# A change to a kernel

A Trainium2 kernel in raw Bass. Each change is traced through the code before it is run; then its result is given, and at the end why.

## The inputs

From the reference program:

~~~python
kernel_name = 'mk_decoder_postln_d2_seqx_r8_2d2056'
~~~

The reference program's inputs, by name, type and shape:

~~~text
x: float32 [2, 512, 128]
ctx_768: float32 [2, 77, 96]
mask_BxS_bf1: bool [2, 512]
mask_BxS2_bf1: bool [2, 77]
L0_attn_w_attn: float32 [128, 384]
L0_attn_w_proj: float32 [128, 128]
L0_xattn_Wq: float32 [128, 128]
L0_xattn_Wk: float32 [96, 128]
L0_xattn_Wv: float32 [96, 128]
L0_xattn_W_film_in: float32 [128, 256]
L0_xattn_b_film_in: float32 [256]
L0_xattn_W_film_out: float32 [128, 256]
L0_xattn_b_film_out: float32 [256]
L0_xattn_g_norm_in: float32 [128]
L0_xattn_b_norm_in: float32 [128]
L0_xattn_g_norm_out: float32 [128]
L0_xattn_b_norm_out: float32 [128]
L0_xattn_g_ffn: float32 [128]
L0_xattn_b_ffn: float32 [128]
L0_xattn_W1: float32 [128, 512]
L0_xattn_b1: float32 [512]
L0_xattn_W2: float32 [512, 128]
L0_xattn_b2: float32 [128]
L0_xattn_log_dt: float32 [128]
L0_xattn_A_re: float32 [128, 64]
L0_xattn_A_im: float32 [128, 64]
L0_xattn_C_re: float32 [128, 64]
L0_xattn_C_im: float32 [128, 64]
L0_xattn_D_skip: float32 [128]
L0_xattn_mod_gate: float32 []
L0_ffn_sim_matrix: float32 [128, 16]
L0_ffn_gates: float32 [16]
L0_ffn_q_proj: float32 [16, 128, 64]
L0_ffn_k_proj: float32 [16, 128, 64]
L0_ffn_v_proj: float32 [16, 128, 64]
L0_ffn_o_proj: float32 [16, 64, 128]
L1_attn_Wq: float32 [64, 128]
L1_attn_Wk: float32 [64, 128]
L1_attn_Wv: float32 [64, 128]
L1_attn_Qc: float32 [8, 64, 64]
L1_attn_Vc: float32 [8, 64, 128]
L1_attn_Wa_w: float32 [512, 128]
L1_attn_Wa_b: float32 [512]
L1_attn_Wo: float32 [128, 1024]
L1_attn_gamma: float32 [128]
L1_attn_beta: float32 [128]
L1_xattn_Wq: float32 [128, 128]
L1_xattn_bq: float32 [128]
L1_xattn_Wk: float32 [96, 128]
L1_xattn_bk: float32 [128]
L1_xattn_Wv: float32 [96, 128]
L1_xattn_bv: float32 [128]
L1_xattn_Wo: float32 [128, 128]
L1_xattn_bo: float32 [128]
L1_ffn_Wg: float32 [128, 16]
L1_ffn_W1: float32 [16, 128, 256]
L1_ffn_b1: float32 [16, 256]
L1_ffn_W11: float32 [16, 128, 256]
L1_ffn_b11: float32 [16, 256]
L1_ffn_W2: float32 [16, 256, 128]
L1_ffn_b2: float32 [16, 128]
L1_ffn_Ws1: float32 [128, 512]
L1_ffn_bs1: float32 [512]
L1_ffn_Ws11: float32 [128, 512]
L1_ffn_bs11: float32 [512]
L1_ffn_Ws2: float32 [512, 128]
L1_ffn_bs2: float32 [128]
~~~

## The kernel

This version passes the check below. Parts that the changes do not touch are left out, as marked.

~~~python
from contextlib import ExitStack
import numpy as np
import concourse.bass as bass
from concourse import mybir
F32 = mybir.dt.float32
BF16 = mybir.dt.bfloat16
U8 = mybir.dt.uint8
U32 = mybir.dt.uint32
ALU = mybir.AluOpType
ACT = mybir.ActivationFunctionType
AX = mybir.AxisListType
P = 128
B, T, C = 2, 512, 128
NT = B * T // P
HT = NT // B
BANKS = 8
F32R = mybir.dt.float32r
VERY_LOW = -3.0e38
def spread(ap, axis, shape):
    return ap.unsqueeze(axis).broadcast_to(shape)
# ... lines 21 to 24 left out
        ins = pe.matmul(out, weights[w], data[d], start=(start and n == 0),
                        stop=(stop and n == 2), **kw)
# ... lines 27 to 33 left out
        self.eng, self.sem, self.n = eng, sem, start
    def mark(self, ins):
        ins.then_inc(self.sem, 1)
        self.n += 1
    def wait(self):
        self.eng.wait_ge(self.sem, self.n)
# ... lines 40 to 44 left out
        self.ps, self.filled, self.drained, self.use = ps, filled, drained, use
# ... lines 46 to 48 left out
    def ready(self, eng):
        eng.wait_ge(self.filled, self.use)
    def taken(self, eng):
        eng.wait_ge(self.drained, self.use)
class Ring:
    def __init__(self, core):
        self.core, self.uses = core, [0] * BANKS
# ... lines 56 to 68 left out
        self.filled = [self.sem(f"bank{k}_filled") for k in range(BANKS)]
        self.drained = [self.sem(f"bank{k}_drained") for k in range(BANKS)]
        self.ring = Ring(self)
# ... lines 72 to 78 left out
    def sem(self, name):
        return self.ctx.enter_context(self.nc.semaphore(name))
# ... lines 81 to 95 left out
        for group, dst, src in self.to_load:
# ... lines 97 to 104 left out
        self.core, self.at, self.end = core, at, end
# ... lines 106 to 112 left out
        self.core.tiles[name] = self(name, shape, dt)
# ... lines 114 to 116 left out
        self.core = core
# ... lines 118 to 127 left out
        self.core = core
# ... lines 129 to 137 left out
    def dve(self, dve, step, src, dst, eps=1e-5, ready=None):
        k = self.on_dve % 2
        self.on_dve += 1
        var, root, square = self.var[:, k], self.root[:, k], self.square[:, k]
        for i in range(HT):
            step.mark(dve.bn_stats(self.stats[:, k, i], src[:, i]))
        step.wait()
        for i in range(HT):
            step.mark(dve.bn_aggr(self.mean_var[:, k, i], self.stats[:, k, i]))
        step.wait()
        dve.tensor_scalar(var, self.mean_var[:, k, :, 1], eps, None, ALU.add).then_inc(self.variance_ready, 1)
        dve.wait_ge(self.root_ready, self.on_dve)
        step(dve.tensor_tensor(square, root, root, ALU.mult))
        step(dve.scalar_tensor_tensor(square, square, -0.5, var, ALU.mult, ALU.mult))
        step(dve.scalar_tensor_tensor(root, square, 1.5, root, ALU.add, ALU.mult))
        for i in range(HT):
            ins = dve.tensor_scalar(dst[:, i], src[:, i], self.mean_var[:, k, i, 0:1], root[:, i:i + 1],
                                    ALU.subtract, ALU.mult)
            if ready is None:
                step.mark(ins)
            else:
                ins.then_inc(ready, 1)
# ... lines 160 to 162 left out
    def act(self, act, step):
        k = self.on_act % 2
        self.on_act += 1
        act.wait_ge(self.variance_ready, self.on_act)
        step(act.activation(self.log[:, k], self.var[:, k], ACT.Ln))
        act.activation(self.root[:, k], self.log[:, k], ACT.Exp, scale=-0.5).then_inc(self.root_ready, 1)
# ... lines 169 to 173 left out
def load_all(core, x):
# ... lines 175 to 192 left out
    core.ident16, core.bias16 = (core.tile(n, [P, P], BF16) for n in ("ident16", "bias16"))
    core.size = core.tile("x_size", [P, NT + NE])
    core.gates = core.nc.dram_tensor("ea_gates", [NE, B, T], F32, kind="Internal").ap()
    core.rounded, core.w_split = core.sem("ea_operands_rounded"), core.sem("ea_weights_split")
    named = [p for p in plan if p[0] != "x"]
    for group, name, shape, dt, _ in named:
        if name in KEPT:
            core.resident(name, shape or list(io[name].shape), dt)
    core.experts_at = core.room("experts_room", EXPERTS_ROOM, core.experts)
    core.first_at = core.room("first_room", FIRST_ROOM, core.early)
    core.first = Region(core, core.first_at, core.first_at + FIRST_ROOM)
    for group, name, shape, dt, _ in named:
# ... lines 205 to 210 left out
    core.to_load_first = [p for p in plan if p[0] == "ssk"]
    core.to_load = [p for p in plan if p[0] != "ssk"]
def load_waves(core, waves, experts):
    io = core.io
    core.waves_to_load = send(core, [("kernel_dft", whole(waves.resident(n, [P, LT, T])), io[n].rearrange("(l p) f -> p l f", p=P))
                for n in ("cos_lag", "sin_lag")])
    experts.resident("w_qkv", list(io["w_qkv"].shape))
    experts.resident("w_o", [P, NE // 2, P])
    core.experts_to_load = send(core, [("ea", whole(core.tiles["w_qkv"]), io["w_qkv"]),
                ("ea", whole(core.tiles["w_o"]), io["w_o"].rearrange("(j e) d c -> (e d) j c", e=2))])
def whole(tile):
    return tile[tuple(slice(None) for _ in tile.shape)]
def late(core, plan, group, name, shape=None, dt=F32, src=None):
# ... lines 224 to 240 left out
    plan.append(("em", whole(core.tiles["em_causal"]), io["causal"]))
    core.slots = core.nc.dram_tensor("em_slots", [SLOTS * P, ROW], F32, kind="Internal").ap()
    core.results = core.nc.dram_tensor("em_results", [(2 * NT + SLOTS) * P, P], F32, kind="Internal").ap()
    core.pool_dma = [core.sem(f"em_pool_dma{n}_landed") for n in range(NT)]
# ... lines 245 to 250 left out
            plan.append(("em", core.tiles[name][:, units], io[name][:, units]))
# ... lines 252 to 254 left out
    for group, _, _ in plan:
        counts[group] = counts.get(group, 0) + 16
    for group, n in counts.items():
        core.loaded[group] = (core.sem(f"{group}_loaded"), n)
    return plan
def linear_attention(core, sb, kernel, x, out):
    H, D = 16, C // 16
    STRIPS, SH = 4, 4
    SW = P // STRIPS
    DIAG = SW + D
    def sem(name):
        return core.sem("lin_" + name)
# ... lines 267 to 270 left out
    qT = sb("lin_qT", [P, NT, P])
# ... lines 272 to 275 left out
    ones = sb("lin_ones", [P, P])
# ... lines 277 to 279 left out
    exp_of = sb("lin_exp_of", [P, 2, 512])
    relu_of = sb("lin_relu_of", [P, 2, 512])
    q_strip = sb("lin_q_strip", [P, 2, SH, P])
    scores = sb("lin_scores", [P, 2, STRIPS, SH, P])
# ... lines 284 to 286 left out
    features = []
# ... lines 288 to 300 left out
    for stage, g in order():
        plan += [f"{n[:2]}{g}{n[2:]}" if stage == "features" else f"{n}{g}" for n in stage_banks[stage]]
    ring = core.ring.plan(plan, range(STRIPS, BANKS - 1))
    running = core.bank[BANKS - 1][:, 0:2 * P]
    scored = core.banks[:, 0:STRIPS, :].rearrange("p r (j t) -> p r j t", j=SH)
# ... lines 306 to 312 stand in the diff
    scores_ready, scores_masked = sem("scores_ready"), sem("scores_masked")
# ... lines 314 to 318 left out
    def half(b):
        return slice(HT * b, HT * b + HT)
# ... lines 321 to 324 left out
    def tensor(pe):
        core.wait_loaded(pe, "x", "lin")
        def project_features(b):
# ... lines 328 to 337 left out
            for half in range(2):
                s = ring[f"ks{b}{half}"]
                s.claim(pe)
                for i in range(2):
                    ins = pe.matmul(s.ps[:, 2 * i * P:2 * (i + 1) * P], xT[:, 2 * half + i], w_attn[:, P:3 * P],
# ... lines 343 to 349 stand in the diff
            for r in range(STRIPS):
                pe.matmul(core.bank[r][:, :], kT[strip(r), g], q_strip[strip(r), g % 2], start=True,
                          stop=True).then_inc(scores_ready, 1)
        def gather(g):
# ... lines 354 to 356 left out
            if g == 0:
# ... lines 358 to 364 stand in the diff
                pe.matmul(running[:, 0:P], k_rows[:, g], v_diagonal(g), start=first, stop=False,
                          skip_group_check=True)
                pe.matmul(running[:, P:2 * P], k_rows[:, g], ones[:, :], start=False, stop=True,
# ... lines 368 to 390 left out
    def scalar(act):
        def features_of(b):
            s = ring[f"xT{b}"]
            s.ready(act)
            act.copy(xT[:, :], s.ps[:, :]).then_inc(s.drained, 1)
            if b == 0:
                load_exp_and_log(act)
            for n in range(4 * b, 4 * b + 4):
                name, _, _ = features[n]
# ... lines 400 to 406 stand in the diff
                w = 512 if name[1] != "s" else 2 * P
                act.activation(exp_of[:, n % 2, 0:w], src, ACT.Exp).then_inc(elu_exp, 1)
                ins = act.activation(relu_of[:, n % 2, 0:w], src, ACT.Relu)
                if name[1] != "s":
                    ins.then_inc(s.drained, 1)
                else:
                    ins.then_inc(k_rows_relu, 1)
                    act.wait_ge(pads_ready, 2)
                    g = HT * b + 2 * (int(name[3]))
                    for i in range(2):
                        ins = act.copy(v_diagonal(g + i),
                                       s.ps[:, (2 * i + 1) * P:(2 * i + 2) * P].rearrange(
# ... lines 419 to 425 stand in the diff
            pool.wait_ge(pads_ready, 2)
            pool.memset(diagonal(one_pad[:, :]), 1.0).then_inc(pads_ready, 1)
# ... lines 428 to 440 stand in the diff
            dve.tensor_reduce(strip_head[:, :], head_of[:, :].rearrange("p (r j) -> p j r", r=STRIPS), AX.X,
# ... lines 442 to 445 left out
            step.wait()
        def features_of(b):
            for n in range(4 * b, 4 * b + 4):
                name, dst, _ = features[n]
                dve.wait_ge(elu_exp, n + 1)
                if name[1] != "s":
                    ring[name].taken(dve)
                    w = 512
                else:
                    dve.wait_ge(k_rows_relu, 2 * b + n % 4 - 1)
# ... lines 456 to 462 stand in the diff
                ring[f"y{g - 2}"].ready(dve)
            dve.tensor_tensor(scores[:, g % 2].rearrange("p r j t -> p (r j) t"),
                              scored.rearrange("p r j t -> p (r j) t"),
                              spread(causal[:, :], 1, [P, H, P]), ALU.mult).then_inc(scores_masked, 1)
# ... lines 467 to 488 left out
        def norm(b):
# ... lines 490 to 493 left out
NMODE, HD2, G = 64, 32, 77
LA, LB = 32, 16
# ... lines 496 to 499 left out
class StateSpaceKernel:
    def __init__(self, core, region):
        def sb(name, shape, dt=F32):
            return region("ssk_" + name, shape, dt)
        def sem(name):
            return core.sem("ssk_" + name)
        self.core, self.t = core, core.tiles
        self.wave = [sb(f"near_wave{n}", [P, P, LB]) for n in range(2)]
        self.angle = sb("far_angle", [P, P, LA])
# ... lines 509 to 511 left out
        self.small = [sb(f"small{n}", [P, P]) for n in range(10)]
        self.round = sb("round", [P, 1])
        self.far = self.t["far"]
# ... lines 515 to 522 left out
        self.fractions, self.sines = sem("fractions"), sem("sines")
        self.sizes = sem("sizes")
        self.weights_ready = sem("weights_ready")
        self.near_done, self.far_done = core.sem("near_done"), core.sem("far_done")
        self.taps_out, self.taps_in = core.sem("taps_out"), core.sem("taps_in")
    def half(self, n):
        return slice(n * P // 2, (n + 1) * P // 2)
    def turn_of(self, which, n):
        return 2 * (which == "far") + n + 1
# ... lines 532 to 535 left out
        for group, dst, src in self.core.to_load_first:
# ... lines 537 to 544 left out
    def small_waves(self, act):
        small, turn = self.small, float(2 * np.pi)
# ... lines 547 to 552 left out
    def near_turns(self, act, n):
        act.wait_ge(self.turn_ready, 1)
        for b in range(LB):
            act.activation(self.wave[n][:, :, b], self.turn[:, :], ACT.Identity, scale=float(b),
                           bias=self.t["ssk_phase"][:, 1 + n:2 + n]).then_inc(self.angles, 1)
    def far_turns(self, act):
        for a in range(LA):
            act.activation(self.angle[:, :, a], self.turn[:, :], ACT.Identity, scale=float(LB * a),
                           bias=self.t["ssk_phase"][:, 0:1]).then_inc(self.angles, 1)
    def wholes(self, act, which, n):
        act.wait_ge(self.round_ready, 1)
        act.wait_ge(self.angles, LB * (n + 1) if which == "near" else 2 * LB + LA)
        if which == "far":
            act.wait_ge(self.fractions, self.turn_of("near", n))
        act.activation(self.whole[n], self.flat(which, n), ACT.Identity, bias=self.round[:, 0:1]
                       ).then_inc(self.whole_ready, 1)
    def fraction(self, dve, which, n):
        dve.wait_ge(self.whole_ready, self.turn_of(which, n))
# ... lines 571 to 573 left out
    def sine(self, act, which, n):
        x = self.flat(which, n)
        act.wait_ge(self.fractions, self.turn_of(which, n))
        act.activation(x, x, ACT.Sin, scale=-float(2 * np.pi)).then_inc(self.sines, 1)
    def near_sizes_of(self, act):
        act.wait_ge(self.z_ready, 1)
        for b in range(LB):
            act.activation(self.near[:, :, b], self.zr[:, :], ACT.Exp, scale=float(b)).then_inc(self.sizes, 1)
    def far_sizes_of(self, act, lags):
        act.wait_ge(self.fractions, self.turn_of("far", 1))
        for a in lags:
            act.activation(self.far[:, :, a], self.zr[:, :], ACT.Exp, scale=float(LB * a)
                           ).then_inc(self.sizes, 1)
    def turns(self, dve, step):
        are, aim = self.t["modes"][:, 0], self.t["modes"][:, 1]
        turn, small = self.turn[:, :], self.small
        self.core.wait_loaded(dve, "ssk")
        dve.wait_ge(self.dt_ready, 1)
        dve.tensor_tensor(self.zr[:, :], self.dt[:, :], are, ALU.mult).then_inc(self.z_ready, 1)
# ... lines 593 to 596 left out
        dve.tensor_tensor(small[1][:, :], turn, small[4][:, :], ALU.subtract).then_inc(self.small_fraction, 1)
    def steps_to_weights(self, dve, step):
# ... lines 599 to 601 left out
        th, sin, half, em, cm, re, im, nr, ni, q = (self.small[n][:, :] for n in (0, 2, 3, 4, 5, 6, 7, 8, 9, 1))
# ... lines 603 to 609 left out
        step(dve.tensor_tensor(nr, cre, re, ALU.mult))
        step(dve.tensor_tensor(q, cim, im, ALU.mult))
        step(dve.tensor_tensor(nr, nr, q, ALU.subtract))
# ... lines 613 to 625 stand in the diff
        dve.scalar_tensor_tensor(cm, cm, 2.0, re, ALU.mult, ALU.mult).then_inc(self.weights_ready, 1)
        step(dve.tensor_tensor(em, ni, are, ALU.mult))
# ... lines 628 to 634 stand in the diff
        pool.wait_ge(self.weights_ready, 2)
        pool.wait_ge(self.sines, self.turn_of("near", 1))
# ... lines 637 to 640 left out
        step.wait()
        for d in parts:
            w = [x[:, d] for x in self.wave]
            step.mark(pool.tensor_tensor(w[0], w[0], w[1], ALU.add))
        step.wait()
# ... lines 646 to 660 stand in the diff
                                self.near[:, 32 * j + d], start=True, stop=True, skip_group_check=True)
# ... lines 662 to 671 left out
def cross_attention_ssm(core, x, x_ready, out):
    nc = core.nc
    t = core.tiles
    H = 4
    sb, late = core.first, core.tail
    def sem(name):
        return core.sem("xa_" + name)
    ident = t["ident"]
    rows = {n: t["rows"][:, a:b] for n, (a, b) in core.rows.items()}
    bias = {n: t["cols"][:, a:b] for n, (a, b) in core.cols.items()}
    xT = sb("xa_xT", [P, HT, P])
# ... lines 683 to 689 stand in the diff
    left = sb("xa_left", [P, 2, H, G])
    top = sb("xa_top", [P, 2, 4, H, 8])
    prob = sb("xa_prob", [P, 2, H, G])
    total = sb("xa_total", [P, 2, H])
# ... lines 694 to 699 stand in the diff
        late.resident(name, [P, LT, P])
    meanT = late("xa_meanT", [G, NT, P])
    cT = late("xa_cT", [P, NT, P])
    film = late("xa_film", [P, NT, 4, P])
# ... lines 704 to 714 left out
    ring = core.ring.plan(plan, range(6))
# ... lines 716 to 725 left out
    ring.update(core.ring.plan([n for stage, b in order[2:] for n in work[b][stage]], (3, 4, 5, 6, 0, 1, 2, 7)))
    consts_ready, ones_ready = sem("consts_ready"), sem("ones_ready")
    selected, shifted = sem("selected"), sem("shifted")
    exps = sem("exps")
    mean_ready = sem("mean_ready")
# ... lines 731 to 737 stand in the diff
    part_ready, y_ready = sem("part_ready"), sem("y_ready")
# ... lines 739 to 741 left out
    def half(b):
        return slice(HT * b, HT * b + HT)
# ... lines 744 to 749 left out
    def tensor(pe):
        def consts():
# ... lines 752 to 765 left out
            pe.matmul(s.ps[:, :], ones[:, :], t["film_bias"][:, :], start=True, stop=True).then_inc(s.filled, 1)
        def queries(b):
# ... lines 768 to 777 left out
        def score(g):
# ... lines 779 to 788 stand in the diff
            s.claim(pe)
            for n, name in enumerate(("g_ffn", "b_ffn")):
                ins = pe.matmul(s.ps[:, n:n + 1], rows[name][0:1, :], ones[:, 0:1], start=True, stop=True,
# ... lines 792 to 800 left out
        def kernel_of():
            core.wait_loaded(pe, "kernel_dft")
            pe.wait_ge(core.kernel.taps_in, 16)
# ... lines 804 to 811 left out
        def mean_of(b):
# ... lines 813 to 816 left out
                ins = pe.transpose(s.ps[0:G, i * P:(i + 1) * P], mean[:, HT * b + i], ident[:, :])
# ... lines 818 to 823 stand in the diff
            pe.matmul(s.ps[:, :], v[:, b], meanT[:, half(b)], start=True, stop=True).then_inc(s.filled, 1)
            s.taken(pe)
# ... lines 826 to 833 stand in the diff
            for name, w in ((f"xr{b}", t["cos_half"]), (f"xi{b}", t["sin_half"])):
# ... lines 835 to 881 left out
    def scalar(act, step):
        def move(name, dst, src=None):
            s = ring[name]
            s.ready(act)
            act.copy(dst, s.ps[:, :] if src is None else src(s)).then_inc(s.drained, 1)
        def values():
            move("values", v[:, :, :], lambda s: s.ps[0:G, 0:B * P])
# ... lines 889 to 900 stand in the diff
            if b == 0:
                ring["b1"].taken(act)
            for j in range(4):
                s = ring[f"up{b}{j}"]
                s.ready(act)
                act.activation(up[:, j, half(b)], s.ps[:, :].rearrange("p (i t) -> p i t", i=HT), ACT.Gelu,
                               bias=b1[:, j:j + 1]).then_inc(s.drained, 1)
        def taps():
            move("taps", lags[:, :, :], lambda s: s.ps[:, :].rearrange("p (d b) -> p b d", b=LB))
        def columns_of():
            move("norm_cols", norm_cols[:, :], lambda s: s.ps[:, 0:2])
            ring["norm_cols"].taken(act)
            act.mul(w1[:, :], t["xa_w1"][:, :], norm_cols[:, 0:1]).then_inc(w1_ready, 1)
# ... lines 914 to 919 left out
        def round_experts():
            core.wait_loaded(act, "ea_small", "ea")
            act.copy(core.ident16[:, :], ident[:, :]).then_inc(core.rounded, 1)
# ... lines 923 to 931 stand in the diff
            if g >= 2:
                pool.wait_ge(mean_ready, g - 1)
            pool.tensor_tensor(prob[:, k], score[:, k], spread(top[:, k, 0, :, 0], 2, [P, H, G]),
                               ALU.subtract).then_inc(shifted, 1)
        def weigh(g):
# ... lines 937 to 940 left out
        def average(g):
# ... lines 942 to 946 left out
        def scale(b):
            hb = half(b)
            filmed(pool, b)
            pool.wait_ge(normed, b + 1)
            step(pool.tensor_tensor(u[:, hb], u[:, hb], film[:, hb, 0], ALU.mult))
            pool.tensor_tensor(u[:, hb], u[:, hb], film[:, hb, 1], ALU.add).then_inc(u_ready, 1)
        def skip(b):
# ... lines 954 to 958 left out
            pool.tensor_tensor(film[:, hb, 3], film[:, hb, 3], x[:, hb], ALU.add).then_inc(carried_ready, 1)
# ... lines 960 to 965 left out
        def move_bias(b):
            pool.wait_ge(x_ready, HT * (b + 1))
            pool.tensor_tensor(x_bias[:, half(b)], x[:, half(b)], spread(rows["b_out"], 1, [P, HT, P]),
                               ALU.add).then_inc(x_bias_ready, 1)
        def split_experts(n):
# ... lines 971 to 996 stand in the diff
                    if r:
                        dve.wait_ge(step.sem, step.n - (H - 1))
                    step.mark(dve.max(top[:, k, r, hh], src[:, k, hh]))
                for hh in range(H):
                    dve.wait_ge(step.sem, step.n - (H - 1))
# ... lines 1002 to 1016 left out
        def film_of(b):
            for g in range(HT * b, HT * b + HT):
                s = ring[f"film{g}"]
                s.ready(dve)
                dve.scalar_tensor_tensor(film[:, g].rearrange("p k c -> p (k c)"), s.ps[:, :],
                                         rows["mod_gate"],
                                         film_const[:, :, :, :].rearrange("p o k c -> p (o k c)"),
                                         ALU.mult, ALU.add).then_inc(s.drained, 1)
        def scale(b):
            hb = half(b)
            filmed(dve, b)
            dve.wait_ge(normed, b + 1)
            step(dve.tensor_tensor(u[:, hb], u[:, hb], film[:, hb, 0], ALU.mult))
            dve.tensor_tensor(u[:, hb], u[:, hb], film[:, hb, 1], ALU.add).then_inc(u_ready, 1)
# ... lines 1031 to 1044 left out
        def combine(b):
            dve.wait_ge(part_ready, 2 * b + 2)
            dve.tensor_tensor(yr[:, :], part[0][:, :], part[1][:, :], ALU.subtract).then_inc(y_ready, 1)
# ... lines 1048 to 1051 left out
        def modulate(b):
# ... lines 1053 to 1061 left out
            dve.tensor_tensor(xt[:, hb], xt[:, hb], film[:, hb, 3], ALU.add).then_inc(xt_ready, 1)
# ... lines 1063 to 1065 left out
        def finish(b):
# ... lines 1067 to 1074 left out
            step.wait()
# ... lines 1076 to 1084 left out
        def setup():
# ... lines 1086 to 1088 left out
            for b in range(B):
# ... lines 1090 to 1098 stand in the diff
            s = ring["consts"]
            s.ready(dve)
            const = s.ps[:, :].rearrange("p (o k c) -> p o k c", o=2, k=2)
            step.mark(dve.tensor_scalar(film_const[:, :, 0], const[:, :, 0], rows["mod_gate"], 1.0, ALU.mult,
                                        ALU.add))
            dve.tensor_scalar(film_const[:, :, 1], const[:, :, 1], rows["mod_gate"], None, ALU.mult
                              ).then_inc(s.drained, 1)
            s.taken(dve)
            step.wait()
        def move_b1():
            s = ring["b1"]
            s.ready(dve)
            dve.tensor_tensor(b1[:, :], s.ps[:, 0:4], bias["xa_b1"], ALU.add).then_inc(s.drained, 1)
        def begin():
            dve.memset(ones[:, :], 1.0).then_inc(ones_ready, 1)
# ... lines 1114 to 1117 left out
def first_layers(core, x, mid, out):
    nc = core.nc
    lin_at = core.first.end - LIN_ROOM
    core.tail = Region(core, lin_at, core.first.end)
    experts = Region(core, core.experts_at, core.experts_at + EXPERTS_ROOM)
    kernel = core.kernel = StateSpaceKernel(core, experts)
# ... lines 1124 to 1126 left out
    core.w_high, core.w_low = (high_and_low(f"w_qkv_{n}", [P, NE // 2, 3 * HD], F32R) for n in ("high", "low"))
    lin = linear_attention(core, Region(core, lin_at, core.first.end), kernel, x, mid)
    ssm = cross_attention_ssm(core, mid, lin["ready"], out)
    assert core.first.at <= lin_at
    with nc.Block() as block:
        @block.sync
        def _(sp):
            core.issue_loads(sp)
            sp.wait_ge(kernel.near_done, 4)
# ... lines 1136 to 1142 stand in the diff
        def _(pe):
            one, two = lin["tensor"](pe), ssm["tensor"](pe)
            for stage, g in lin["order"]():
# ... lines 1146 to 1148 left out
            for g in range(HT):
                two["score"](g)
            two["queries"](1)
# ... lines 1152 to 1164 stand in the diff
            two["up"](0)
# ... lines 1166 to 1172 left out
        def _(act):
            step = core.steps(act, "act")
            one, two = lin["scalar"](act), ssm["scalar"](act, step)
# ... lines 1176 to 1181 left out
            for n in range(2):
                kernel.near_turns(act, n)
                kernel.wholes(act, "near", n)
            kernel.far_turns(act)
# ... lines 1186 to 1192 stand in the diff
                    kernel.sine(act, which, n)
            load_exp_and_log(act)
            kernel.far_sizes_of(act, range(0, LA // 2))
# ... lines 1196 to 1215 stand in the diff
            core.norm.act(act, step)
            two["context"](1)
            two["turned"](0)
# ... lines 1219 to 1225 left out
            for _ in range(2 * B - 1):
                core.norm.act(act, step)
            core.keep("act", step)
# ... lines 1229 to 1246 stand in the diff
                if g + 1 == HT:
                    two["shift"](HT)
            two["skip"](1)
# ... lines 1250 to 1257 left out
        def _(dve):
            step = core.steps(dve, "dve")
            one, two = lin["vector"](dve, step), ssm["vector"](dve, step)
            kernel.turns(dve, step)
            one["heads"]()
# ... lines 1263 to 1275 stand in the diff
                elif g in (4, 5):
# ... lines 1277 to 1290 stand in the diff
            two["select"](2)
# ... lines 1292 to 1294 left out
            two["b1"]()
# ... lines 1296 to 1302 stand in the diff
            two["invert"](5)
# ... lines 1304 to 1318 left out
            step.wait()
            core.keep("dve", step)
NE, HD = 16, 64
def expert_attention(core, x, out):
    nc = core.nc
    t = core.tiles
    with ExitStack() as ctx:
        def sb(name, shape, dt=F32):
            return core.tile("ea_" + name, shape, dt, ctx)
        def sem(name):
            return ctx.enter_context(nc.semaphore("ea_" + name))
        ident = t["ident"]
        rows = {n: t["rows"][:, a:b] for n, (a, b) in core.rows.items()}
# ... lines 1332 to 1338 left out
        ones = sb("ones", [P, P])
# ... lines 1340 to 1343 left out
        scale = sb("scale", [P, NT, NE])
# ... lines 1345 to 1358 left out
        qT, kT = sb("qT", [HD, NT, P]), sb("kT", [HD, NT, P])
# ... lines 1360 to 1368 left out
        ring = core.ring.plan(["xT0", "size", "xT1", "logit"], range(4, BANKS))
# ... lines 1370 to 1387 left out
        def half(b):
            return slice(HT * b, HT * b + HT)
# ... lines 1390 to 1779 left out
NP = NH // 2
# ... lines 1781 to 1783 left out
BEFORE, WHOLE, AFTER, OWN, NSC = 0, NB, NB + 1, 2 * NB + 1, 3 * NB + 1
# ... lines 1785 to 1788 left out
        def sb(name, shape, dt=F32):
            return core.tile("ga_" + name, shape, dt, ctx)
        def sem(name):
            return ctx.enter_context(nc.semaphore("ga_" + name))
        ident = t["ident"]
        rows = {n: t["rows"][:, a:b] for n, (a, b) in core.rows.items()}
# ... lines 1795 to 1802 left out
        ones = sb("ones", [P, P])
# ... lines 1804 to 1813 left out
        scale_log, scale = two("scale_log", NP, NSC), sb("scale", [P, 3, NP, NSC])
        k_rows = two("k_rows", NP, P)
        scores = two("scores", 2, NP, P)
# ... lines 1817 to 1837 left out
        ring = core.ring.plan(plan, range(BANKS))
# ... lines 1839 to 1854 left out
        def half(b):
            return slice(HT * b, HT * b + HT)
# ... lines 1857 to 2280 left out
def cross_attention(core, x, out):
    nc = core.nc
    t = core.tiles
    H, D = 16, C // 16
    CLAMP = 10000.0
    AHEAD = 4
    STRIPS, SH = 4, 4
    SW = P // STRIPS
    with ExitStack() as ctx:
        def sb(name, shape, dt=F32):
            return core.tile("ca_" + name, shape, dt, ctx)
        def sem(name):
            return ctx.enter_context(nc.semaphore("ca_" + name))
        ident = t["ident"]
        rows = {n: t["rows"][:, a:b] for n, (a, b) in core.rows.items()}
        bias = {n: t["cols"][:, a:b] for n, (a, b) in core.cols.items()}
        xT = sb("xT", [P, NT, P])
        qT = sb("qT", [P, NT, P])
# ... lines 2299 to 2324 left out
        ring = core.ring.plan(plan, range(STRIPS, BANKS))
        core.slots_cleared = core.sem("slots_cleared")
# ... lines 2327 to 2331 left out
        shifted, exps = sem("shifted"), sem("exps")
        x_bias_ready = sem("x_bias_ready")
        def half(b):
            return slice(HT * b, HT * b + HT)
# ... lines 2336 to 2551 left out
HE = 256
# ... lines 2553 to 2560 left out
def expert_mlp(core, x, out):
    nc = core.nc
    t = core.tiles
    with ExitStack() as ctx:
        def sb(name, shape, dt=F32):
            return core.tile("em_" + name, shape, dt, ctx)
        def sem(name):
            return ctx.enter_context(nc.semaphore("em_" + name))
        ident = t["ident"]
        rows = {n: t["rows"][:, a:b] for n, (a, b) in core.rows.items()}
# ... lines 2571 to 2575 left out
        ones = sb("ones", [P, P])
# ... lines 2577 to 2603 left out
        NS, NW, NY = 4, 3, NT
# ... lines 2605 to 2607 left out
        weights = sb("weights", [P, NW, 2, HE])
# ... lines 2609 to 2628 left out
        ring = core.ring.plan(plan, range(BANKS))
        ones_ready = sem("ones_ready")
        shifted, exps = sem("shifted"), sem("exps")
# ... lines 2632 to 2639 left out
        weights_ready = [sem(f"weights{k}_ready") for k in range(2)]
        back_loaded = [sem(f"back{b}_loaded") for b in range(B)]
        def half(b):
            return slice(HT * b, HT * b + HT)
# ... lines 2644 to 2987 left out
                def move(n):
                    s = ring[f"down{n}"]
                    s.ready(dve)
                    if n >= NY:
                        stored(dve, n - NY)
                    dve.tensor_copy(y_slot[:, n % NY], s.ps[:, 0:P]).then_inc(s.drained, 1)
# ... lines 2994 to 3036 left out
    for n, _ in names:
# ... lines 3038 to 3042 left out
        core = Core(nc, ctx, io)
        core.result, core.stored = out, core.sem("stored")
        core.norm = Norm(core)
        core.rows, core.cols = places(ROWS, ROW_SIZE, P), places(COLS, COL_SIZE, 1)
# ... lines 3047 to 3136 left out
~~~

## The check

Each version is built for the chip and then run in the instruction-level simulator with its race detector on. The run must end, and the outputs must be finite and agree with the reference within bounds. A version can fail by a data race, a semaphore race, a deadlock, NaN or inf, wrong values, a read of memory that it has not written, or a refusal by the build. The simulator fills memory that was never written with NaN and refuses most reads of bytes that still belong to an earlier tile.

## Change 1, to the kernel above

~~~diff
--- before.py
+++ after.py
@@ -306,7 +306,7 @@
     pads_ready = sem("pads_ready")
     elu_exp = sem("elu_exp")
     k_rows_relu = sem("k_rows_relu")
-    elu_done = sem("elu_done")
+    elu_done = [sem(f"elu{b}_done") for b in range(B)]
     v_ready = sem("v_ready")
     heads_ready = sem("heads_ready")
     strip_ready = sem("strip_ready")
@@ -343,7 +343,7 @@
                                     start=True, stop=True)
                 ins.then_inc(s.filled, 1)
         def score(g):
-            pe.wait_ge(elu_done, 4 * (g // HT) + 2)
+            pe.wait_ge(elu_done[g // HT], 2)
             pe.wait_ge(strip_ready, g + 1)
             if g:
                 pe.wait_ge(scores_masked, g)
@@ -358,7 +358,7 @@
                 pe.wait_ge(pads_ready, 5)
             pe.wait_ge(v_ready, g // 2 + 1)
             ring[f"ks{g // HT}{g % HT // 2}"].taken(pe)
-            pe.wait_ge(elu_done, 4 * (g // HT) + 4)
+            pe.wait_ge(elu_done[g // HT], 4)
             if not last:
                 if g == HT:
                     pe.wait_ge(state_ready, HT - 1)
@@ -400,7 +400,7 @@
                 s = ring[name]
                 s.ready(act)
                 if n >= 2:
-                    act.wait_ge(elu_done, n - 1)
+                    act.wait_ge(elu_done[(n - 2) // 4], (n - 2) % 4 + 1)
                 src = s.ps[:, :]
                 if name[1] == "s":
                     src = s.ps[:, :].rearrange("p (i n) -> p i n", i=2)[:, :, 0:P]
@@ -419,7 +419,7 @@
                                            "p (r j d) -> p r j d", r=STRIPS, j=SH))
                         ins.then_inc(v_ready if i == 0 else s.drained, 1)
         return {"features": features_of}
-    def gpsimd(pool):
+    def gpsimd(pool, step):
         def pads():
             pool.memset(v_pad[:, :, :, :], 0.0).then_inc(pads_ready, 1)
             pool.memset(one_pad[:, :], 0.0).then_inc(pads_ready, 1)
@@ -428,13 +428,28 @@
             pool.memset(ones[:, :], 1.0).then_inc(pads_ready, 1)
             pool.memset(tiny[:, :], 1e-6).then_inc(pads_ready, 1)
             pool.wait_ge(heads_ready, 1)
+        def features_of(b):
+            for n in range(4 * b, 4 * b + 4):
+                name, dst, _ = features[n]
+                pool.wait_ge(elu_exp, n + 1)
+                if name[1] != "s":
+                    ring[name].taken(pool)
+                    w = 512
+                else:
+                    pool.wait_ge(k_rows_relu, 2 * b + n % 4 - 1)
+                    w = 2 * P
+                e = exp_of[:, n % 2, 0:w]
+                step(pool.tensor_scalar(e, e, 1.0, None, ALU.min))
+                pool.tensor_tensor(dst, e.rearrange("p (a c) -> p a c", c=P),
+                                   relu_of[:, n % 2, 0:w].rearrange("p (a c) -> p a c", c=P),
+                                   ALU.add).then_inc(elu_done[1], 1)
         def strips(g):
-            pool.wait_ge(elu_done, 4 * (g // HT) + 1)
+            pool.wait_ge(elu_done[g // HT], 1)
             if g >= 2:
                 pool.wait_ge(scores_ready, STRIPS * (g - 1))
             pool.tensor_tensor(q_strip[:, g % 2], spread(qT[:, g], 1, [P, SH, P]),
                                spread(strip_head[:, :], 2, [P, SH, P]), ALU.mult).then_inc(strip_ready, 1)
-        return {"pads": pads, "strips": strips}
+        return {"pads": pads, "strips": strips, "features": features_of}
     def vector(dve, step):
         def heads():
             core.wait_loaded(dve, "x", "lin")
@@ -456,7 +471,7 @@
                     w = 2 * P
                 dve.scalar_tensor_tensor(dst, exp_of[:, n % 2, 0:w].rearrange("p (a c) -> p a c", c=P), 1.0,
                                          relu_of[:, n % 2, 0:w].rearrange("p (a c) -> p a c", c=P),
-                                         ALU.min, ALU.add).then_inc(elu_done, 1)
+                                         ALU.min, ALU.add).then_inc(elu_done[0], 1)
         def mask(g):
             dve.wait_ge(scores_ready, STRIPS * (g + 1))
             if g >= 2:
@@ -613,13 +628,16 @@
         step(dve.tensor_tensor(ni, cre, im, ALU.mult))
         step(dve.tensor_tensor(q, cim, re, ALU.mult))
         step(dve.tensor_tensor(ni, ni, q, ALU.add))
-    def weights(self, dve, step):
+    def sizes_inverted(self, dve, step):
         are, aim = (self.t["modes"][:, n] for n in (0, 1))
-        em, cm, re, im, nr, ni, q = (self.small[n][:, :] for n in (4, 5, 6, 7, 8, 9, 1))
+        re, im = (self.small[n][:, :] for n in (6, 7))
         step(dve.tensor_tensor(re, are, are, ALU.mult))
         step(dve.tensor_tensor(im, aim, aim, ALU.mult))
         step(dve.tensor_tensor(re, re, im, ALU.add))
         step(dve.reciprocal(re, re))
+    def weights(self, dve, step):
+        are, aim = (self.t["modes"][:, n] for n in (0, 1))
+        em, cm, re, nr, ni, q = (self.small[n][:, :] for n in (4, 5, 6, 8, 9, 1))
         step(dve.tensor_tensor(cm, nr, are, ALU.mult))
         step(dve.tensor_tensor(q, ni, aim, ALU.mult))
         step(dve.tensor_tensor(cm, cm, q, ALU.add))
@@ -628,7 +646,6 @@
         step(dve.tensor_tensor(q, nr, aim, ALU.mult))
         step(dve.tensor_tensor(em, em, q, ALU.subtract))
         dve.scalar_tensor_tensor(em, em, 2.0, re, ALU.mult, ALU.mult).then_inc(self.weights_ready, 1)
-        dve.wait_ge(self.weights_ready, 2)
     def near_product(self, pool, step):
         parts = [slice(32 * j, 32 * j + 32) for j in range(4)]
         shape = [P, 32, LB]
@@ -646,15 +663,16 @@
         pool.wait_ge(self.sizes, LB)
         for d in parts:
             pool.tensor_tensor(self.near[:, d], self.wave[0][:, d], self.near[:, d], ALU.mult).then_inc(self.near_done, 1)
-    def far_product(self, dve, n):
-        dve.wait_ge(self.sines, self.turn_of("far", n))
-        dve.wait_ge(self.sizes, LB + LA)
-        far = self.far[:, self.half(n)]
-        dve.tensor_tensor(far, self.angle[:, self.half(n)], far, ALU.mult).then_inc(self.far_done, 1)
+    def far_product(self, pool):
+        pool.wait_ge(self.sines, self.turn_of("far", 1))
+        pool.wait_ge(self.sizes, LB + LA)
+        for j in range(8):
+            d = slice(16 * j, 16 * j + 16)
+            pool.tensor_tensor(self.far[:, d], self.angle[:, d], self.far[:, d], ALU.mult).then_inc(self.far_done, 1)
     def multiply(self, pe, slot):
         slot.claim(pe)
         pe.wait_ge(self.near_done, 4)
-        pe.wait_ge(self.far_done, 2)
+        pe.wait_ge(self.far_done, 8)
         for d in range(P // 4):
             for j in range(4):
                 ins = pe.matmul(slot.ps[32 * j:32 * j + LA, d * LB:(d + 1) * LB], self.far[:, 32 * j + d],
@@ -683,7 +701,7 @@
     qT = sb("xa_qT", [P, HT, P])
     k_wide = sb("xa_k_wide", [P, B, H, G])
     v = sb("xa_v", [G, B, P])
-    mask_bias = sb("xa_mask_bias", [P, B, G])
+    mask_row = sb("xa_mask_row", [1, B, G])
     text_weight = sb("xa_text_weight", [P, NT])
     ones = sb("xa_ones", [1, P])
     score = sb("xa_score", [P, 2, H, G])
@@ -694,6 +712,7 @@
     mean = sb("xa_mean", [P, NT, G])
     u = sb("xa_u", [P, NT, P])
     film_const = sb("xa_film_const", [P, 2, 2, P])
+    film_row = film_const[0:1].rearrange("p o k c -> p (o k c)")
     norm_cols = sb("xa_norm_cols", [P, 2])
     b1 = sb("xa_b1_moved", [P, 4])
     for name in ("taps", "kernel_re", "kernel_im"):
@@ -731,7 +750,7 @@
     weighed, total_ready = sem("weighed"), sem("total_ready")
     w1_ready = sem("w1_ready")
     carried_ready = sem("carried_ready")
-    normed = sem("normed")
+    unit_ready, normed = sem("unit_ready"), sem("normed")
     u_ready = sem("u_ready")
     x_bias_ready = sem("x_bias_ready")
     skip_ready = sem("skip_ready")
@@ -779,10 +798,11 @@
             ring[f"q{g // HT}"].taken(pe)
             if g == 0:
                 ring["keys"].taken(pe)
-                pe.wait_ge(consts_ready, 1)
+                pe.wait_ge(consts_ready, 2)
             s = ring[f"s{g}"]
             s.claim(pe)
-            pe.matmul(s.ps[:, 0:H * G], qT[:, g % HT], k_wide[:, g // HT], start=True,
+            pe.matmul(s.ps[:, 0:H * G], qT[:, g % HT], k_wide[:, g // HT], start=True, stop=False)
+            pe.matmul(s.ps[:, 0:H * G], ones[:, :], spread(mask_row[0:1, g // HT], 1, [1, H, G]), start=False,
                       stop=True).then_inc(s.filled, 1)
         def columns_of():
             s = ring["norm_cols"]
@@ -818,6 +838,7 @@
             ins.then_inc(s.filled, 1)
         def film_of(b):
             ring["values"].taken(pe)
+            ring["consts"].taken(pe)
             ring[f"meanT{b}"].taken(pe)
             s = ring[f"c{b}"]
             s.claim(pe)
@@ -826,8 +847,10 @@
             for g in range(HT * b, HT * b + HT):
                 s = ring[f"film{g}"]
                 s.claim(pe)
-                pe.matmul(s.ps[:, :], cT[:, g], t["xa_wfilm"][:, :], start=True,
-                          stop=True).then_inc(s.filled, 1)
+                ins = pe.matmul(s.ps[:, :], cT[:, g], t["xa_wfilm"][:, :], start=True, stop=(b == 1))
+                if b == 0:
+                    ins = pe.matmul(s.ps[:, :], ones[:, :], film_row, start=False, stop=True)
+                ins.then_inc(s.filled, 1)
         def forth(b):
             core.wait_loaded(pe, "dft")
             pe.wait_ge(u_ready, b + 1)
@@ -889,12 +912,24 @@
         def queries(b):
             move(f"xT{b}", xT[:, :])
             move(f"q{b}", qT[:, :])
+        def scores(g):
+            if g >= 2:
+                act.wait_ge(shifted, g - 1)
+            move(f"s{g}", score[:, g % 2], lambda s: s.ps[:, 0:H * G].rearrange("p (h g) -> p h g", h=H))
         def exp(g):
             act.wait_ge(shifted, g + 1)
             act.activation(prob[:, g % 2], prob[:, g % 2], ACT.Exp).then_inc(exps, 1)
         def context(b):
             move(f"meanT{b}", meanT[:, half(b)], lambda s: s.ps[0:G, :])
-            move(f"c{b}", cT[:, half(b)])
+            if b:
+                move("c1", cT[:, half(1)])
+            else:
+                s = ring["c0"]
+                s.ready(act)
+                act.mul(cT[:, half(0)], s.ps[:, :], rows["mod_gate"]).then_inc(s.drained, 1)
+        def film_of(b):
+            for g in range(HT * b, HT * b + HT):
+                move(f"film{g}", film[:, g].rearrange("p k c -> p (k c)"))
         def turned(b):
             move(f"hT{b}", hT[:, half(b)])
         def gelu(b):
@@ -923,9 +958,14 @@
             act.copy(core.bias16[:, :], t["causal_bias"][:, :]).then_inc(core.rounded, 1)
             for n in range(3):
                 act.copy(columns(core.w_high, n), columns(t["w_qkv"], 3 + n)).then_inc(core.rounded, 1)
-        return {"values": values, "queries": queries, "exp": exp, "context": context, "turned": turned, "gelu": gelu,
+        return {"values": values, "queries": queries, "scores": scores, "exp": exp, "context": context, "film": film_of, "turned": turned, "gelu": gelu,
                 "taps": taps, "columns": columns_of, "kernel": kernel_of, "round": round_experts}
     def gpsimd(pool, step):
+        def affine(b):
+            pool.wait_ge(unit_ready, HT * (b + 1))
+            step(pool.tensor_tensor(u[:, half(b)], u[:, half(b)], spread(rows["g_in"], 1, [P, HT, P]), ALU.mult))
+            pool.tensor_tensor(u[:, half(b)], u[:, half(b)], spread(rows["b_in"], 1, [P, HT, P]),
+                               ALU.add).then_inc(normed, 1)
         def shift(g):
             k = g % 2
             pool.wait_ge(selected, g + 1)
@@ -971,26 +1011,15 @@
             pool.wait_ge(core.rounded, n + 3)
             low_part(pool, columns(core.w_low, n), columns(t["w_qkv"], 3 + n), columns(core.w_high, n)
                      ).then_inc(core.w_split, 1)
-        return {"shift": shift, "weigh": weigh, "average": average, "scale": scale, "skip": skip, "bias": move_bias,
+        return {"affine": affine, "shift": shift, "weigh": weigh, "average": average, "scale": scale, "skip": skip, "bias": move_bias,
                 "add_bias": add_bias, "split": split_experts}
     def vector(dve, step):
         def norm_in(b):
             dve.wait_ge(x_ready, HT * (b + 1))
-            core.norm.dve(dve, step, x[:, half(b)], u[:, half(b)])
-            step.wait()
-            step(dve.tensor_tensor(u[:, half(b)], u[:, half(b)], spread(rows["g_in"], 1, [P, HT, P]),
-                                   ALU.mult))
-            dve.tensor_tensor(u[:, half(b)], u[:, half(b)], spread(rows["b_in"], 1, [P, HT, P]),
-                              ALU.add).then_inc(normed, 1)
+            core.norm.dve(dve, step, x[:, half(b)], u[:, half(b)], ready=unit_ready)
         def select(g):
             k = g % 2
-            s = ring[f"s{g}"]
-            s.ready(dve)
-            if g >= 2:
-                dve.wait_ge(shifted, g - 1)
-            dve.tensor_tensor(score[:, k], s.ps[:, 0:H * G].rearrange("p (h g) -> p h g", h=H),
-                              spread(mask_bias[:, g // HT], 1, [P, H, G]), ALU.add).then_inc(s.drained, 1)
-            s.taken(dve)
+            ring[f"s{g}"].taken(dve)
             for r in range(K_TOP // 8):
                 src = left if r else score
                 for hh in range(H):
@@ -1090,9 +1119,9 @@
                 dve.tensor_tensor(k_wide[:, b], spread(s.ps[:, b * G:(b + 1) * G], 1, [P, H, G]),
                                   spread(t["head4_of"][:, :], 2, [P, H, G]), ALU.mult
                                   ).then_inc(consts_ready if b else s.drained, 1)
-            step(dve.tensor_copy(mask_bias[:, :, :], t["mask_ctx"][:, :, :]))
-            step.mark(dve.tensor_scalar(mask_bias[:, :, :], mask_bias[:, :, :], 1.0, -VERY_LOW, ALU.subtract,
-                                        ALU.mult))
+            step(dve.tensor_copy(mask_row[:, :, :], t["mask_ctx"][0:1, :, :]))
+            dve.tensor_scalar(mask_row[:, :, :], mask_row[:, :, :], 1.0, -VERY_LOW, ALU.subtract,
+                              ALU.mult).then_inc(consts_ready, 1)
             step(dve.tensor_copy(text_weight[:, :], t["mask_text"][:, :]))
             step.mark(dve.tensor_scalar(text_weight[:, :], text_weight[:, :], 1.0 / H, None, ALU.mult))
             step.mark(dve.memset(total[:, :, :], 0.0))
@@ -1136,7 +1165,7 @@
             for group, dst, src in core.waves_to_load:
                 sp.dma_start(dst, src).then_inc(core.loaded[group][0], 16)
             ssm["sync"](sp)
-            sp.wait_ge(kernel.far_done, 2)
+            sp.wait_ge(kernel.far_done, 8)
             for group, dst, src in core.experts_to_load:
                 sp.dma_start(dst, src).then_inc(core.loaded[group][0], 16)
         @block.tensor
@@ -1152,13 +1181,13 @@
             two["taps"]()
             two["columns"]()
             two["score"](4)
+            two["score"](5)
             two["mean"](0)
             two["film"](0)
-            two["score"](5)
+            two["score"](6)
             two["kernel"]()
-            two["score"](6)
+            two["score"](7)
             two["forth"](0)
-            two["score"](7)
             two["back"](0)
             two["mean"](1)
             two["film"](1)
@@ -1186,7 +1215,6 @@
             for n in range(2):
                 kernel.wholes(act, "far", n)
             kernel.near_sizes_of(act)
-            core.norm.act(act, step)
             kernel.load_waves(act)
             for which in ("near", "far"):
                 for n in range(2):
@@ -1196,20 +1224,30 @@
             core.norm.act(act, step)
             kernel.far_sizes_of(act, range(LA // 2, LA))
             core.norm.act(act, step)
+            core.norm.act(act, step)
             two["values"]()
             two["queries"](0)
+            two["scores"](0)
+            two["scores"](1)
+            two["queries"](1)
             two["exp"](0)
-            two["queries"](1)
+            two["scores"](2)
             two["exp"](1)
+            two["scores"](3)
             two["taps"]()
             two["columns"]()
             two["exp"](2)
+            two["scores"](4)
             two["exp"](3)
+            two["scores"](5)
             two["context"](0)
             core.norm.act(act, step)
+            two["film"](0)
             two["exp"](4)
+            two["scores"](6)
             two["kernel"]()
             two["exp"](5)
+            two["scores"](7)
             two["exp"](6)
             two["round"]()
             two["exp"](7)
@@ -1229,18 +1267,23 @@
         @block.gpsimd
         def _(pool):
             step = core.steps(pool, "pool")
-            one, two = lin["gpsimd"](pool), ssm["gpsimd"](pool, step)
+            one, two = lin["gpsimd"](pool, step), ssm["gpsimd"](pool, step)
             kernel.constants(pool)
             one["pads"]()
             for g in range(NT):
                 one["strips"](g)
+                if g == 1:
+                    one["features"](1)
             kernel.near_product(pool, step)
+            kernel.far_product(pool)
+            two["affine"](0)
             two["shift"](0)
             for g in range(NT):
                 two["weigh"](g)
                 if g == HT:
                     two["scale"](0)
                     two["skip"](0)
+                    two["affine"](1)
                 if g + 1 < NT and g + 1 != HT:
                     two["shift"](g + 1)
                 two["average"](g)
@@ -1263,13 +1306,15 @@
             kernel.steps_to_weights(dve, step)
             one["features"](0)
             one["mask"](0)
-            kernel.weights(dve, step)
-            one["features"](1)
             two["begin"]()
             for g in range(NT):
                 one["carry"](g)
                 if g + 1 < NT:
                     one["mask"](g + 1)
+                if g == 0:
+                    kernel.sizes_inverted(dve, step)
+                elif g == 1:
+                    kernel.weights(dve, step)
                 one["divide"](g)
                 if g in (1, 2):
                     kernel.fraction(dve, "near", g - 1)
@@ -1277,14 +1322,12 @@
                     kernel.fraction(dve, "far", g - 4)
                 if g:
                     one["add"](g - 1)
-                if g == 5:
+                if g == 6:
                     one["norm"](0)
             one["add"](NT - 1)
             one["norm"](1)
             two["setup"]()
             two["norm_in"](0)
-            for n in range(2):
-                kernel.far_product(dve, n)
             two["select"](0)
             two["select"](1)
             two["invert"](0)
@@ -1296,7 +1339,6 @@
             two["invert"](3)
             two["select"](4)
             two["norm_in"](1)
-            two["film"](0)
             two["select"](5)
             two["invert"](4)
             two["select"](6)
~~~

### Trace

1. Hunks in diff order.
- `elu_done` becomes `elu{0,1}_done`; the PE, Act and Pool waits are re-indexed.
- Pool gains lin `features_of(1)` over `exp_of`, `relu_of` and `dst`; DVE keeps batch 0.
- `weights` splits off `sizes_inverted` (small 6 and 7), and its closing DVE wait is removed.
- `far_product` moves to Pool in 8 pieces; the `far_done` target goes from 2 to 8 on PE and SP.
- `mask_bias` [P,2,77] becomes `mask_row` [1,2,77]; `film_row` views partition 0 of `film_const`; `unit_ready` is new.
- Score PSUM gets a K=1 matmul that adds the mask, and `consts_ready` is awaited at 2.
- Film of batch 0 gets a K=1 matmul that adds `film_row`; `cT` is scaled by `mod_gate` on Act, which also drains scores and film(0).
- `affine` moves to Pool, and `select` loses its add and its `shifted` wait.
- PE, Act, Pool and DVE call orders change.

2. elu counters. Act waits `elu_done[(n - 2) // 4], (n - 2) % 4 + 1`: n=2 gives elu0≥1, n=4 elu0≥3, n=5 elu0≥4, n=6 elu1≥1, n=7 elu1≥2. Each names the consumer of slot n%2 two trips earlier. DVE adds 4 to elu0 and Pool adds 4 to elu1, one producer each. PE's waits for 2 and 4 per half match.

3. Pool features. For n=4 Pool waits `elu_exp` 5 and the bank's drain, which Act gives after Relu. For n=6 it waits `k_rows_relu` 2+2-1=3, the first ks of batch 1. The in-place `min` sits in `step(...)`, which is marked and waited, so the following add reads finished bytes. All operands are SBUF, so GpSimd's lack of a PSUM port does not matter.

4. Can Pool block at `features(1)` after `strips(1)`? Strips 0 and 1 wait only on elu0≥1. DVE formerly ran features(1) after mask(0) and before carry(0), so PE could already deliver those projections with only strip 0 and mask 0 done. Strip 4 waits elu1≥1, issued earlier on the same queue. No cycle forms.

5. Weights. `sizes_inverted` runs at g=0 and `weights` at g=1, both after `steps_to_weights`; `re` stays in small 6 between them. The removed `weights_ready` wait guarded DVE only. Pool still has `pool.wait_ge(self.weights_ready, 2)`.

6. Far product. `turn_of("far", 1)` is 4 and sizes reach 16+32=48. Eight slices of 16 cover 128, giving 8 increments; PE and SP wait for 8. SP loads experts over `angle` only after that. Act issues the second half of the sizes after the first `norm.act`, which pairs with DVE norm(0) at g=6; fractions 1 to 4 arrive at g=1, 2, 4, 5, before it. Act's sines therefore finish first.

7. Norm pairing. The old Act stream had four `norm.act` calls up to and including the one after context(0). The new one drops one before `load_waves` and adds one before `values`, so four remain, for norm(0), norm(1), norm_in(0), norm_in(1). Act reaches its first only after the sines, and DVE's norm(0) follows all fractions.

8. Affine. norm_in marks `unit_ready` four times per half; Pool waits 4, then 8. `normed` gets one increment per half, matching the b+1 waits in both `scale` versions. The two Pool operations on `u` are separated by a step.

9. Score mask. DVE's K=1 row is (mask-1)·3e38, either 0 or -3e38, finite in fp32. Lhs [1,128] and rhs [1,4,77] give 308 columns, within a 512-column bank; the second matmul has `start=False` on bits the first set. `consts_ready` gets k_wide b=1, then `mask_row`, so 2 covers both. The Trainium skill's PSUM page says a matmul without the first flag adds where the bit is set, which is this case.

10. Does `select` lose protection for `top[k]`, read by shift(g-2)? Act's `scores(g)` waits `shifted` g-1 before it drains s{g}, and DVE waits that drain through `ring[f"s{g}"].taken(dve)`. The order holds transitively, and `score[k]` has the same guard.

11. Film. `mod_gate` was a per-partition scalar in `film_of`, so scaling `cT` before the product is equivalent; `film_const` comes from ones-matmuls and row-wide gates, so row 0 stands for every partition. The first `film_const` half is only step-marked, while the consts drain hangs on the second. DVE's `step.wait()` in setup precedes select, which precedes Pool's mean and the meanT0 drain that PE awaits, so both halves are ordered. DVE film(0) is removed and Act film(0) drains the same four slots.

12. Call cycle at batch change. Act runs scores(4), exp(3), scores(5), context(0), norm.act, film(0), exp(4). scores(5) needs shift(3); context(0) needs average(3); norm.act needs DVE norm_in(1), which follows select(4), which needs scores(4). Pool g=4 runs weigh(4) after exp(4), scale(0) after film(0), affine(1) after norm_in(1), then shift(5) after select(5), which needs scores(5). Everything advances.

13. `qT` is a single half-buffer. PE issues score 0 to 3 before queries(1), so the q1 fill follows those reads; Act's move of q1 waits on that fill. With s2 and s3 undrained at that point, the claims of xT1 and q1 matter; their banks are set in left-out lines.

14. PE now issues score(5) before mean(0), and score(6) and (7) earlier. `core.ring.plan(plan, range(6))` is not altered, and its list and the plan rule are left out. If s5 shared a bank as a later use than meanT0, c0 or a film slot, PE would block on its own claim. The six names between old s4 and s5 make that plausible in a six-bank rotation, but the printed lines do not establish it.

15. Weighing: printed waits close every moved read and count. The riskiest new access is `select` overwriting `top[k]`, closed by `act.wait_ge(shifted, g - 1)` ahead of the drain that DVE awaits. The residual risk is a deadlock over the unchanged bank plan. A pass is the likelier forecast.

Verdict before the run: it passes the check (chance of passing: 60 in 100).

### Result

The version passed the check.

## Why change 1 passed

A near version failed with a semaphore race:

~~~text
SemaphoreRace: Pool (I-1499) increments semaphore 152:lin_elu_done from 4 to 5 and is not ordered after Activation (I-1180)'s wait for it >= 4, which can be met by DVE (I-1769) (incremented it to 4) and also by this update: on hardware the wait may pass after either.
~~~

From that version to this one:

~~~diff
--- before.py
+++ after.py
@@ -307,5 +307,5 @@
     elu_exp = sem("elu_exp")
     k_rows_relu = sem("k_rows_relu")
-    elu_done = sem("elu_done")
+    elu_done = [sem(f"elu{b}_done") for b in range(B)]
     v_ready = sem("v_ready")
     heads_ready = sem("heads_ready")
@@ -344,5 +344,5 @@
                 ins.then_inc(s.filled, 1)
         def score(g):
-            pe.wait_ge(elu_done, 4 * (g // HT) + 2)
+            pe.wait_ge(elu_done[g // HT], 2)
             pe.wait_ge(strip_ready, g + 1)
             if g:
@@ -359,5 +359,5 @@
             pe.wait_ge(v_ready, g // 2 + 1)
             ring[f"ks{g // HT}{g % HT // 2}"].taken(pe)
-            pe.wait_ge(elu_done, 4 * (g // HT) + 4)
+            pe.wait_ge(elu_done[g // HT], 4)
             if not last:
                 if g == HT:
@@ -401,5 +401,5 @@
                 s.ready(act)
                 if n >= 2:
-                    act.wait_ge(elu_done, n - 1)
+                    act.wait_ge(elu_done[(n - 2) // 4], (n - 2) % 4 + 1)
                 src = s.ps[:, :]
                 if name[1] == "s":
@@ -443,7 +443,7 @@
                 pool.tensor_tensor(dst, e.rearrange("p (a c) -> p a c", c=P),
                                    relu_of[:, n % 2, 0:w].rearrange("p (a c) -> p a c", c=P),
-                                   ALU.add).then_inc(elu_done, 1)
+                                   ALU.add).then_inc(elu_done[1], 1)
         def strips(g):
-            pool.wait_ge(elu_done, 4 * (g // HT) + 1)
+            pool.wait_ge(elu_done[g // HT], 1)
             if g >= 2:
                 pool.wait_ge(scores_ready, STRIPS * (g - 1))
@@ -472,5 +472,5 @@
                 dve.scalar_tensor_tensor(dst, exp_of[:, n % 2, 0:w].rearrange("p (a c) -> p a c", c=P), 1.0,
                                          relu_of[:, n % 2, 0:w].rearrange("p (a c) -> p a c", c=P),
-                                         ALU.min, ALU.add).then_inc(elu_done, 1)
+                                         ALU.min, ALU.add).then_inc(elu_done[0], 1)
         def mask(g):
             dve.wait_ge(scores_ready, STRIPS * (g + 1))
@@ -1182,11 +1182,11 @@
             two["columns"]()
             two["score"](4)
+            two["score"](5)
             two["mean"](0)
             two["film"](0)
-            two["score"](5)
+            two["score"](6)
             two["kernel"]()
-            two["score"](6)
+            two["score"](7)
             two["forth"](0)
-            two["score"](7)
             two["back"](0)
             two["mean"](1)
~~~

The place most likely to break is the hand-over of the ELU work between engines: DVE finishes batch 0 and Pool finishes batch 1. In the near version both incremented one `elu_done`. The message shows Pool's I-1499 taking it from 4 to 5, not ordered after Activation's wait for it >= 4, which DVE's I-1769 is meant to meet. That wait is likely the n=5 trip of `act.wait_ge(elu_done, n - 1)`.

Pool's first batch-1 trip needs only `elu_exp` 5, given at n=4, and the drain after that trip's Relu. Both come before Act's n=5 wait. So Pool's increment may arrive before DVE's fourth, and a count of 4 no longer proves that DVE has finished with slot 1 of `exp_of` and `relu_of`.

The version shown gives each producer its own semaphore: `then_inc(elu_done[0], 1)` on DVE, `then_inc(elu_done[1], 1)` on Pool. Act waits `elu_done[(n - 2) // 4], (n - 2) % 4 + 1`, so n=5 waits elu0 >= 4, which Pool cannot raise. In the kernel before change 1, DVE made all eight increments. The deciding rule, from the message, is that a wait must not be meetable by an increment from another engine that is ordered neither after the wait nor after the increments it counts. The diff also reorders PE's score calls; the message does not concern them.

On a chip. No chip run of this version is shown, and a pass in the simulator leaves that open.

The trace in hindsight. Step 2 decided it: "one producer each", with n=5 mapped to elu0≥4, is exactly what the near version lacked, though the step does not say how a shared count fails.

Step 5 is false in "after `steps_to_weights`; `re` stays in small 6 between them" only if something writes small 6 between; the printed DVE calls show none, so it stands. The counts recomputed (48 sizes, 8 `far_done`, 308 columns, `consts_ready` 2, four `norm.act`) hold.

Steps 13 and 14 rested on left-out bank plans. The pass settles for the simulator the doubt over PE's earlier scores: no deadlock arose.

Step 11 gives a wrong reason. `cT` holds channels on its partitions and `film` holds tokens, so a per-partition scalar does not by itself pass through the product. Scaling `cT` is equivalent only if `mod_gate` has the same value on every partition, which the printed lines do not show and the passed value check bears out.

To carry over. When part of a counted job moves to a second engine, check every wait on its semaphore for increments of the other engine that can arrive early; one semaphore per producer keeps each threshold unambiguous where that producer's own increments are ordered among themselves, as DVE's and Pool's are here.
